# A change to a kernel

A Trainium2 kernel in raw Bass. Each change is traced through the code before it is run; then its result is given, and at the end why.

## The inputs

The reference program's inputs, by name, type and shape:

~~~text
L0_attn_x: float32 [4, 1024, 128]
L0_attn_w_q: float32 [128, 128]
L0_attn_w_k: float32 [128, 128]
L0_attn_w_v: float32 [128, 128]
L0_ffn_wg: float32 [128, 8]
L0_ffn_W: float32 [8, 128, 128]
L0_ffn_b: float32 [8, 128]
L1_attn_Wu: float32 [128, 128]
L1_attn_bu: float32 [128]
L1_attn_Wv: float32 [128, 128]
L1_attn_bv: float32 [128]
L1_attn_W1: float32 [64, 64]
L1_attn_b1: float32 [64]
L1_attn_W2: float32 [64, 64]
L1_attn_b2: float32 [64]
L1_attn_W3: float32 [64, 128]
L1_attn_b3: float32 [128]
L1_attn_Wo: float32 [128, 128]
L1_attn_bo: float32 [128]
L1_ffn_Wg: float32 [128, 8]
L1_ffn_W1: float32 [8, 128, 256]
L1_ffn_b1: float32 [8, 256]
L1_ffn_W2: float32 [8, 256, 128]
L1_ffn_b2: float32 [8, 128]
~~~

## The kernel

This version passes the check below. Parts that the changes do not touch are left out, as marked.

~~~python
from contextlib import ExitStack
import numpy as np
import concourse.bass as bass
from concourse import mybir
F32 = mybir.dt.float32
BF16 = mybir.dt.bfloat16
I32 = mybir.dt.int32
ALU = mybir.AluOpType
ACT = mybir.ActivationFunctionType
X = mybir.AxisListType.X
P = 128
D = 128
B, L = 4, 1024
T = B * L
NT = T // P
J = L // P
E = 8
CAP = T // E
H1 = 256
ROWW = D + 1
SLOTS0 = E * CAP
TILES0 = SLOTS0 // P
UNROLL = 8
HT = NT // 2
# ... lines 25 to 27 left out
FAR = 65536.0
FO = 64
KS = (0, 4, 2, 10, 1, 9, 5, 13)
NC = len(KS)
NFFT = 2 * L
RC = float(np.sqrt(0.5))
TC = float(np.cos(np.pi / 8))
TAU = float(np.tan(np.pi / 8))
HALF = 2
W = (B // HALF) * D
VGW = D + E
SCALE = float(D) ** -0.5
CONST = {}
# ... lines 41 to 48 left out
NCONST = _const_columns()
# ... lines 50 to 72 left out
    iv[0, 1, 0] = (-1.0) ** t
    iv[0, 2, 64:] = 2 * np.cos(th8).T
    iv[0, 3, 64:] = 2 * np.sin(th8).T
    iv[0] /= NFFT
    lay = lambda m: np.ascontiguousarray(m.transpose(2, 0, 1, 3).reshape(P, -1), np.float32)
    return lay(fw), lay(iv)
def rope_tables():
    theta = np.float32(10000.0 ** (-2.0 * (np.arange(D // 2) - 1.0) / D))
    ang = np.arange(L, dtype=np.float32)[:, None] * theta.astype(np.float32)[None, :]
    ang = ang.astype(np.float64)
    co = np.repeat(np.cos(ang), 2, axis=1).T
    si = np.repeat(np.sin(ang), 2, axis=1).T * np.where(np.arange(D) % 2, -1.0, 1.0)[:, None]
    return np.ascontiguousarray(np.stack([co, si], 1).reshape(P, -1), np.float32)
def position_table():
    pos = np.arange(L, dtype=np.float32)[:, None]
    div = np.exp(np.arange(0, FO, 2, dtype=np.float32) * np.float32(-(np.log(np.float32(10000.0)) / np.float32(FO))),
                 dtype=np.float64).astype(np.float32)
    ang = (pos * div.astype(np.float32)).astype(np.float32).astype(np.float64)
    pe = np.zeros((L, FO), np.float32)
    pe[:, 0::2] = np.sin(ang)
    pe[:, 1::2] = np.cos(ang)
    return np.ascontiguousarray(pe.T)
def constants():
    c = np.zeros((P, NCONST), np.float32)
    p = np.arange(P)
    put = lambda name, v: c.__setitem__((slice(None), slice(*CONST[name])), np.broadcast_to(v, (P, CONST[name][1] - CONST[name][0])))
    put("ident", np.eye(P))
    put("before", (p[:, None] < p[None, :]))
    put("mask", np.where(p[None, :] > p[:, None], -1e38, 0.0))
    e = np.arange(E)
    put("rank", E - e)
    put("e_cap", e * CAP)
    put("carry", np.tile(np.arange(NT) > 0, E))
    put("carry_half", np.tile(np.arange(HT) > 0, E))
    t = np.arange(L, dtype=np.float32).reshape(J, P).T
    put("decay", 0.5 * np.exp(np.float32(-0.01) * t))
    put("minus_half", -0.5)
    put("tile_no", np.arange(TILES1H))
    token = np.arange(T).reshape(NT, P).T
    c = c.view(np.int32)
    for name, v in (("token", token), ("token2", 2 * token), ("token2b", 2 * token + 1)):
        c[:, slice(*CONST[name])] = v
    return c.view(np.float32)
R0_REL, R0_OH, R0_CUM = 2, 6, 11
R1_AT, R1_STEPS = 15, 30
R1_REL, R1_M2, R1_OH, R1_CUM = 2, 7, 12, 18
def routing_step(h, step):
    return R1_AT + R1_STEPS * h + step
RAD_F = 22
N_L1W = E + 4
FILT_RADIX_AT, FILT_DFT_AT = 3, 6
SPLIT_AT = 9
GATES_AT = (24, 25, 29)
NORM_AT = {23: [(0, 0), (0, 1)], 24: [(1, 0), (1, 1)], 27: [(2, 0)], 28: [(2, 1)]}
COUNTS_AT = 27
PARTS = (slice(0, 96), slice(32, 64), slice(64, 96), slice(64, 96))
MOE0_FROM = 8
GROUP = CAP // P
ADD_BEFORE_MAX = {22: (4, 8), 23: (12, 16), 25: (20, 24), 29: (24, 28), 31: (28, 30)}
ADD_BEHIND_ROW = {21: (0, 4), 22: (8, 12), 24: (16, 20)}
ROUTING_BEFORE_MAX = {26: 6, 28: 8}
ROUTING_BEHIND_ROW = {26: 6, 27: 10, 28: R1_STEPS}
W_RING = 6
RING_PAIRS = W_RING // 2
W_COLS = H1 + 2 + 3 * D
B1_AT, W2_AT, B2_AT = H1, H1 + 2, H1 + 2 + 2 * D
PAIRS1 = TILES1 // 2
RING = (16, 15)
LAYER_TURNS = 16 * TILES0 // RING[0]
def turn(l, n):
    return 16 * (n // RING[l] + 1) + l * LAYER_TURNS
def projections_at(n):
    at = {1: [(0, 1)]}
    for b in range(1, B):
        at[J * b - 4] = [(b, 0)]
        at[J * b - 2] = [(b, 1)]
    return at.get(n, [])
def gates_at(n):
    return n in GATES_AT
def expert0_at(n):
    return [n - MOE0_FROM] if 0 <= n - MOE0_FROM < E else []
BV_AT, BU_AT, BO_AT = 0, D, 2 * D
NBIAS = 3 * D
PRELUDE = -3
VU_ORDER = (0, 1, 2, 3, 8, 9, 10, 11, 4, 5, 12, 13, 6, 7, 14, 15)
FORWARD_AT, INVERSE_AT, BACK_AT = (None, 4), (0, 8), (14, 21)
RADIX_FIRST = 10
RADIX_AT = {0: 6, 1: 6, 2: 5, 3: 5, 4: 1, 5: 1, 6: 1, 7: 1}
RADIX_AT.update({r: 5 if r in (8, 9, 10, 14, 15, 16) else 4 for r in range(8, 21)})
SUM_AT, SUM_PIECES = 26, 4
SCATTER_IN_PRELUDE, SCATTER_PIECES = 12, 2
NORM_IN_SCATTER = (4, 12)
FIRST_INV_MATS = {3: (0, 1), 5: (2, 3), 14: (4, 5, 6, 7)}
INV_MATS_AFTER, FW_MATS_AFTER = 24, 16
BACK_A_AFTER = 58
ISSUES_APART = 2
ISSUES_APART_IN_ROUNDS = 2
def conv_at(r):
    if r == PRELUDE:
        vu = [("vu", k) for k in range(len(VU_ORDER))]
        return (vu[:5] + [("t", 2 * B - 2), ("t", 2 * B - 1)] + vu[5:8] + [("g", B - 1)] + vu[8:12] + [("rc", 2)] + vu[12:]
                + [("fw", c) for c in range(NC)])
    if FORWARD_AT[1] <= r < FORWARD_AT[1] + NC // 2:
        return [("fw", NC + 2 * (r - FORWARD_AT[1]) + u) for u in range(2)]
    for h in range(HALF):
        at = INVERSE_AT[h]
        if at <= r < at + NC // 2:
            return [("inv", NC * h + 2 * (r - at) + u) for u in range(2)]
        k = r - BACK_AT[h]
        if 0 <= k <= 4:
            return ([("yt", 4 * h + k)] if k < 4 else []) + ([("wo", 4 * h + k - 1)] if k else [])
    return []
def two_layer_kernel(nc, x_in, cst_in, rope_in, fw_in, iv_in, pe_in, wqk_in, wvg_in, w0_in, b0_in,
                     fsmall_in, wv_in, wu_in, wg1_in, bvuo_in, wo_in,
                      w12_in, out):
    ctx = ExitStack()
    with ctx:
        def sb(name, shape, dt=F32):
            return ctx.enter_context(nc.sbuf_tensor(name, shape, dt))
        def ps(name, shape):
            return ctx.enter_context(nc.psum_tensor(name, shape, F32))
        def sem(name):
            return ctx.enter_context(nc.semaphore(name))
        slots0 = nc.dram_tensor("slots0", (SLOTS0, ROWW), F32, kind="Internal").ap()
        slots1 = nc.dram_tensor("slots1", (SLOTS1, ROWW), F32, kind="Internal").ap()
        moe0 = nc.dram_tensor("moe0", (T, D), F32, kind="Internal").ap()
        moe1 = nc.dram_tensor("moe1", (2 * T, D), F32, kind="Internal").ap()
        xres = sb("xres", [P, NT, D])
        row = sb("row", [P, NT, ROWW])
        xT = sb("xT", [P, T])
        cst = sb("cst", [P, NCONST])
        identb = sb("identb", [P, P], BF16)
        beforeb = sb("beforeb", [P, P], BF16)
        maskb = sb("maskb", [P, P], BF16)
        onesb = sb("onesb", [P, P], BF16)
        w0 = sb("w0", [P, E, D])
        bias = sb("bias", [P, NBIAS])
        biasb = sb("biasb", [P, NBIAS], BF16)
        pickb = sb("pickb", [P, P], BF16)
        w12 = sb("w12", [P, E, W_COLS])
        ring = sb("ring", [P, W_RING * W_COLS])
        wv = sb("wv", [P, D])
        wu = sb("wu", [P, D])
        wg1 = sb("wg1", [P, E])
# ... lines 217 to 254 left out
        WORK = 17408
        work = sb("work", [P, WORK])
        place = [0]
        def part(n, shape=None, **kw):
            a = work[:, place[0]:place[0] + n]
            place[0] += n
            assert place[0] <= WORK
            return a.rearrange(shape, **kw) if shape else a
# ... lines 263 to 302 left out
        S = [ps(f"psS{n}", [P, 2, 512]) for n in range(2)]
        TP = [ps(f"psT{n}", [P, 512]) for n in range(2)]
        O = [ps(f"psO{n}", [P, 512]) for n in range(2)]
        SB = [S[0][:, 0, :], S[0][:, 1, :], S[1][:, 0, :], S[1][:, 1, :]]
        def col(name, shape=None, **kw):
            a = cst[:, CONST[name][0]:CONST[name][1]]
            return a.rearrange(shape, **kw) if shape else a
        def table(k, half=None):
            a = tables[:, k, :, :].rearrange("p e i -> p (e i)")
            return (a if half is None else a[:, 0:E * HT]).rearrange("p (e i) -> p e i", e=E)
        def logits(half=None):
            a = lg[:, :, :].rearrange("p e i -> p (e i)")
            return (a if half is None else a[:, E * HT * half:E * HT * (half + 1)]).rearrange("p (e i) -> p e i", e=E)
        def one_hots(half=None):
            a = ohb[:, :, :].rearrange("p e i -> p (e i)")
            return a if half is None else a[:, 0:E * HT]
        REL, SCORE, EXPL, OH1, OH2, CUM = range(6)
        def ei(a):
            return a[:, :, :].rearrange("p e i -> p i e")
        def flat(a):
            return a[:, :, :].rearrange("p e i -> p (e i)")
        def over_e(a, n=NT):
            return a[:, 0:n].unsqueeze(1).to_broadcast([P, E, n])
        def over_i(name, n=NT):
            return col(name).unsqueeze(2).to_broadcast([P, E, n])
# ... lines 328 to 374 left out
        rope_done = sem("rope_done")
        s_full = sem("s_full")
        max_done = sem("max_done")
        exp_done = sem("exp_done")
        bias_done = sem("bias_done")
        pt_full = sem("pt_full")
        pt_act = sem("pt_act")
        pt_dve = sem("pt_dve")
        o_full = sem("o_full")
        rrec_done = sem("rrec_done")
        o_done = sem("o_done")
        xs_loaded = [sem(f"xs_loaded{m}") for m in range(RING[0])]
        sent_back = [sem(f"sent_back{m}") for m in range(RING[0])]
        e_t = [sem(f"e_t{l}") for l in range(2)]
        e_xT = [sem(f"e_xT{l}") for l in range(2)]
        e_y = [sem(f"e_y{l}") for l in range(2)]
        e_ys = [sem(f"e_ys{l}") for l in range(2)]
        e_w = sem("e_w")
        e_h = sem("e_h")
        e_ha = sem("e_ha")
        y0_loaded = [sem(f"y0_loaded{g}") for g in range(B)]
        y0_used = sem("y0_used")
        uvg_full = sem("uvg_full")
        uv_taken = sem("uv_taken")
        g_full = sem("g_full")
        lg1_done = sem("lg1_done")
        slot1_ready = sem("slot1_ready")
        expert_ready = sem("expert_ready")
        sent1 = [sem(f"sent1_{n}") for n in range(3)]
        ids2_done = sem("ids2_done")
        rad = sem("rad")
        x_full = sem("x_full")
        pmul = sem("pmul")
        x_free = sem("x_free")
        y_ready = sem("y_ready")
        b_full = sem("b_full")
        b_free = sem("b_free")
        conv_done = sem("conv_done")
        yt_full = sem("yt_full")
        yt_free = sem("yt_free")
        wo_full = sem("wo_full")
        wo_done = sem("wo_done")
        back_a_loaded = [sem(f"back_a_loaded{b}") for b in range(2)]
        back_loaded = [sem(f"back_loaded{n}") for n in range(NT // 8)]
        gated2 = sem("gated2")
        sums_a = sem("sums_a")
        out_a = sem("out_a")
        out_ready = sem("out_ready")
        stored = sem("stored")
        issued = sem("issued")
        T_USES, O_USES = [], []
        for n in range(NT):
            T_USES += [("p", n, c) for c in range((n % J + 4) // 4)]
            if n == FILT_RADIX_AT - 1:
                T_USES += [("h", 0), ("h", 1)]
            if n in (FILT_DFT_AT, FILT_DFT_AT + 1):
                T_USES += [("f", 2 * (n - FILT_DFT_AT) + u) for u in range(2)]
            if n:
                O_USES.append(("o", n - 1))
            T_USES += [("x", e) for e in expert0_at(n)]
            O_USES += [("y", e) for e in expert0_at(n - 1)]
            if gates_at(n):
                g = GATES_AT.index(n)
                T_USES += [("t", 2 * g), ("t", 2 * g + 1)]
                O_USES.append(("g", g))
            if n == COUNTS_AT:
                O_USES.append(("c", 1))
        O_USES.append(("o", NT - 1))
        T_AT = {use: u for u, use in enumerate(T_USES)}
        O_AT = {use: u for u, use in enumerate(O_USES)}
        SECOND = [n for n in range(NT) if n % J >= 4]
        def t_bank(*use):
            return TP[T_AT[use] % 2]
        def o_bank(*use):
            return O[O_AT[use] % 2]
        def pt_full_at(n, c):
            return sum(use[0] == "p" for use in T_USES[:T_AT[("p", n, c)] + 1])
        def wait_emptied(eng, uses, u):
            if u < 2:
                return
            kind, n, *c = uses[u - 2]
            if kind == "p":
                eng.wait_ge(*((pt_dve, SECOND.index(n) + 1) if c[0] else (pt_act, n + 1)))
            elif kind == "c":
                eng.wait_ge(rt, routing_step(n - 1, R1_CUM))
            else:
                if kind == "t":
                    n += 2 * B
                if kind == "h":
                    n = 4 * n + 3
                eng.wait_ge({"h": filt_v_done, "x": e_xT[0], "f": fs_free, "t": tr_free, "g": lg1_done, "o": o_done, "y": e_ys[0]}[kind], n + 1)
        C_USES = [use for r in range(PRELUDE, PAIRS1) for use in conv_at(r)]
        C_AT = {use: u for u, use in enumerate(C_USES)}
        def c_bank(*use):
            return SB[C_AT[use] % 4]
        def wait_c_emptied(eng, *use):
            if C_AT[use] < 4:
                return
            kind, n = C_USES[C_AT[use] - 4]
            if kind == "rc":
                eng.wait_ge(rt, routing_step(n - 1, R1_CUM))
            else:
                done = {"vu": uv_taken, "t": tr_free, "g": lg1_done, "fw": x_free, "inv": b_free, "yt": yt_free, "wo": wo_done}
                eng.wait_ge(done[kind], n + 1 + (2 * B if kind == "t" else 0))
        S_USES = [("pr", 0), ("pr", 1), ("s", 0)]
        for n in range(NT):
            for b, h in projections_at(n):
                S_USES += [("pr", 4 * b + 2 * h + u) for u in range(2)]
            if n + 1 < NT:
                S_USES.append(("s", n + 1))
        LAST_S, seen = {}, {}
        for use in S_USES:
            slot = use[1] % 2 if use[0] == "s" else (use[1] + 1) % 2
            LAST_S[use] = seen.get(slot)
            seen[slot] = use
        def wait_sent_back(eng, l, n):
            eng.wait_ge(sent_back[n % RING[l]], turn(l, n))
        def radix_forward(eng, steps, count, v, a, pm_, ej_, uv_):
            tt, stt = eng.tensor_tensor, eng.scalar_tensor_tensor
            def did(ins):
                ins.then_inc(steps, 1)
                count[0] += 1
                return count[0]
            def after(step):
                eng.wait_ge(steps, step)
# ... lines 500 to 571 left out
            def fill_slots(l, dst, n):
                for i in range(0, n, 8):
                    sp.dma_start(dst[i * P:(i + 8) * P, :].rearrange("(i p) w -> p i w", p=P),
                                 xs[:, :, :]).then_inc(slots_filled[l], 16)
# ... lines 576 to 580 left out
            def load_rows(l, src, n):
                m = n % RING[l]
                if n >= RING[l]:
                    wait_sent_back(sp, l, n - RING[l])
                sp.dma_start(row_slots[l][m], src[n * P:(n + 1) * P, :]).then_inc(xs_loaded[m], 16)
# ... lines 586 to 601 left out
            def wait_sent1(h):
                for s, n in zip(sent1, (HT // 2, HT // 2, HT)):
                    sp.wait_ge(s, 16 * n * (h + 1))
            def load_mats(c, src):
                sp.dma_start(mats[:, c, :, :], src[:, c * 4 * P:(c + 1) * 4 * P]).then_inc(mats_loaded[c], 16)
            def inverse_mats(h, c):
                sp.wait_ge(x_full, NC * h + c + 1)
                load_mats(c, iv_in)
# ... lines 610 to 643 left out
        def _(pool):
# ... lines 645 to 650 left out
            pool.tensor_copy(ids, col("token").bitcast(I32)).then_inc(ids_done, 1)
            def inverse_std(k, a=0, n=J):
                g = slice(J * (k % B) + a, J * (k % B) + a + n)
                pool.wait_ge(aggr_done, J * k + a + n)
                pool.tensor_scalar(veps[:, g], mv[:, g, 1], 1e-5, None, ALU.add).then_inc(veps_done, n)
                pool.wait_ge(veps_done, J * k + a + n)
                pool.tensor_tensor(rstd[:, g], veps[:, g], col("minus_half")[:, 0:n], ALU.pow).then_inc(rstd_done, n)
            n_issued = [0]
            def after_issue(apart=ISSUES_APART):
                n_issued[0] += 1
                if n_issued[0] % apart == 0:
                    pool.wait_ge(issued, n_issued[0])
            def dispatch(h, k, i):
                i += HT * h
                pool.indirect_dma_start(slots1[:, :], bass.IndirectOffsetOnAxis(ap=(slot1, slot2)[k][:, i:i + 1], axis=0),
                                        row[:, i, :], None, bounds_check=SLOTS1 - 1, oob_is_err=False,
                                        engine_sem=issued).then_inc(sent1[2 if k else i % HT // 8], 16)
                after_issue(ISSUES_APART_IN_ROUNDS if h else ISSUES_APART)
            def second_ids(h, g):
                at = slice(HT * h + 8 * g, HT * h + 8 * g + 8)
                pool.wait_ge(sent1[g], 16 * HT // 2 * (h + 1))
                pool.tensor_copy(ids[:, at], col("token2b").bitcast(I32)[:, at]).then_inc(ids_done, 1)
            def scatter_rows(dst, slots, bound, done):
                for i in range(NT):
                    pool.indirect_dma_start(dst[:, :], bass.IndirectOffsetOnAxis(ap=slots[:, i:i + 1], axis=0),
                                            row[:, i, :], None, bounds_check=bound, oob_is_err=False,
                                            engine_sem=issued).then_inc(done, 16)
                    after_issue()
            def send_back(l, n, dst, bound):
                m = n % RING[l]
                pool.wait_ge(e_ys[l], n // 2 + 1 if l else n // GROUP + 1)
                pool.wait_ge(xs_loaded[m], turn(l, n))
                pool.indirect_dma_start(
                    dst[:, :], bass.IndirectOffsetOnAxis(ap=row_slots[l][m][:, D:ROWW].bitcast(I32), axis=0),
                    ys[:, n % UNROLL, :], None, bounds_check=bound, oob_is_err=False,
                    engine_sem=issued).then_inc(sent_back[m], 16)
                after_issue(ISSUES_APART_IN_ROUNDS if l else ISSUES_APART)
            n_pool = [0]
            def times_x_plus_x(t):
                for op in (ALU.mult, ALU.add):
                    pool.tensor_tensor(t[0:FO, :], t[0:FO, :], hx[0:FO, :], op).then_inc(f_pool, 1)
                    n_pool[0] += 1
                    if op == ALU.mult:
                        pool.wait_ge(f_pool, n_pool[0])
            def filter_cubic(k):
                pool.wait_ge(f_act, 3 * k + 2)
                times_x_plus_x(ht)
            def filter_gelu(k):
                pool.wait_ge(f_act, 3 * k + 3)
                times_x_plus_x(hg)
            inverse_std(0)
            inverse_std(1)
            filter_cubic(0)
            inverse_std(2)
            inverse_std(3)
            filter_gelu(0)
            filter_cubic(1)
            filter_gelu(1)
            pool.wait_ge(xn_done, NT)
            pool.wait_ge(ids_done, 1)
            pool.wait_ge(slots_filled[0], 16 * TILES0 // 8)
            pool.wait_ge(slot0_ready, 1)
            scatter_rows(slots0, slot0, SLOTS0 - 1, sent0)
            pool.wait_ge(moe0_filled, 16 * NT // 8)
            for k in range(TILES0):
                send_back(0, k, moe0, T - 1)
            pool.wait_ge(sent0, 16 * NT)
            pool.tensor_copy(ids, col("token2").bitcast(I32)).then_inc(ids_done, 1)
            for g in range(B - 1):
                tiles = slice(J * g, J * g + J)
                inverse_std(B + g)
                pool.wait_ge(rstd_done, J * (B + g + 1))
                pool.tensor_tensor(nbias[:, tiles], mv[:, tiles, 0], rstd[:, tiles], ALU.mult).then_inc(neg_done, 1)
                pool.wait_ge(neg_done, g + 1)
                pool.tensor_scalar(nbias[:, tiles], nbias[:, tiles], -1.0, None, ALU.mult).then_inc(nbias_done, 1)
            pool.wait_ge(ids_done, 2)
            pool.wait_ge(xn_done, NT + NT // 2)
            pool.wait_ge(slots_filled[1], 16 * TILES1 // 8)
            pool.wait_ge(slot1_ready, 2)
            for i in range(HT):
                if i in NORM_IN_SCATTER:
                    inverse_std(2 * B - 1, J // 2 * NORM_IN_SCATTER.index(i), J // 2)
                dispatch(0, 0, i)
            for g in range(2):
                second_ids(0, g)
            pool.wait_ge(ids_done, 4)
            for i in range(HT):
                dispatch(0, 1, i)
            second_half = [(0, i) for i in range(HT)] + [(1, i) for i in range(HT)]
            def dispatch_second(j):
                k, i = second_half[j]
                if k and i == 0:
                    for g in range(2):
                        second_ids(1, g)
                    pool.wait_ge(ids_done, 6)
                dispatch(1, k, i)
            pool.wait_ge(xn_done, 2 * NT)
            pool.wait_ge(slot1_ready, 4)
            for j in range(SCATTER_IN_PRELUDE):
                dispatch_second(j)
            for p in range(PAIRS1):
                for n in (2 * p, 2 * p + 1):
                    send_back(1, n, moe1, 2 * T - 1)
                for j in range(SCATTER_PIECES):
                    at = SCATTER_IN_PRELUDE + SCATTER_PIECES * p + j
                    if at < 2 * HT:
                        dispatch_second(at)
        @block.scalar
        def _(act):
            act.dma_start(fw_small[0:FO + 1, :], fsmall_in).then_inc(filt_loaded, 16)
            act.dma_start(pe_sb[0:FO, :], pe_in).then_inc(filt_loaded, 16)
            act.wait_ge(cst_loaded, 16)
            for o, name in ((identb, "ident"), (beforeb, "before"), (maskb, "mask")):
                act.activation(o[:, :], col(name), ACT.Copy).then_inc(casts_done, 1)
            def take_transposes(k0):
                for u in range(2):
                    act.wait_ge(tr_full, k0 + u + 1)
                    act.activation(xT[:, 512 * ((k0 + u) % 8):512 * ((k0 + u) % 8) + 512], TP[u][:, :],
                                   ACT.Copy).then_inc(tr_free, 1)
            def take_values(g):
                take_transposes(2 * g)
                for u in range(4):
                    n = 4 * g + u
                    i = 2 * n
                    act.wait_ge(vg_full, n + 1)
                    pv = O[n % 2][:, 0:2 * VGW].rearrange("p (i w) -> p i w", w=VGW)
                    act.activation(vsb[:, i:i + 2, :], pv[:, :, 0:D], ACT.Copy)
                    act.activation(lg[:, :, i:i + 2].rearrange("p e i -> p i e"), pv[:, :, D:VGW],
                                   ACT.Copy).then_inc(vg_free, 1)
            def filter_layer(k):
                act.wait_ge(f_full, k + 1)
                act.activation(hx[0:FO, :], S[k][0:FO, :, :].rearrange("p a m -> p (a m)"), ACT.Identity,
                               bias=(f1b, f2b)[k], scale=(1.0, 0.5)[k]).then_inc(f_act, 1)
                act.wait_ge(f_act, 3 * k + 1)
                act.activation(ht[0:FO, :], hx[0:FO, :], ACT.Square, scale=float(np.sqrt(0.044715))).then_inc(f_act, 1)
            def filter_tanh(k):
                act.wait_ge(f_pool, 4 * k + 2)
                act.activation(hg[0:FO, :], ht[0:FO, :], ACT.Tanh, scale=float(np.sqrt(2 / np.pi))).then_inc(f_act, 1)
            act.wait_ge(filt_loaded, 32)
            filter_layer(0)
# ... lines 791 to 797 left out
            def filter_values():
                act.wait_ge(f_full, 3)
                for j in range(J):
                    act.activation(filt_v[:, j, :], t_bank("h", j // 4)[:, (j % 4) * D:(j % 4) * D + D], ACT.Copy,
                                   scale=col("decay")[:, j:j + 1]).then_inc(filt_v_done, 1)
            def filter_spectrum(u):
                act.wait_ge(fs_full, u + 1)
                act.activation(hspec[:, 2 * u:2 * u + 2, :, :].rearrange("p c a d -> p (c a d)"),
                               t_bank("f", u)[:, :], ACT.Copy).then_inc(fs_free, 1)
            def filter_class0():
                act.wait_ge(fs_free, 4)
# ... lines 809 to 812 left out
                act.activation(hspec0[0:1, 1, :, :], hspec0[0:1, 1, :, :], ACT.Copy, scale=0.0).then_inc(hspec_done, 1)
                act.activation(hspec0[0:1, 0, 1, :], hspec[0:1, 0, 1, :], ACT.Copy).then_inc(hspec_done, 1)
            def split_bias(k):
                act.wait_ge(bias_loaded, 16)
                if k:
                    act.wait_ge(split_sub, k)
                act.activation(biasb[PARTS[k], :], bias[PARTS[k], :], ACT.Copy).then_inc(split_done, 1)
            def exp_rows(n):
                i = n % J
                act.wait_ge(bias_done, n + 1)
                if n >= 2:
                    act.wait_ge(pt_full, pt_full_at(n - 2, (i - 2) % J // 4))
                act.activation(prob[n % 2][:, 0:(i + 1) * P],
                               S[n % 2][:, :, :].rearrange("p a m -> p (a m)")[:, 0:(i + 1) * P], ACT.Exp,
                               bias=negmax[:, n:n + 1], scale=SCALE,
                               accum_out=rsum[:, n:n + 1]).then_inc(exp_done, 1)
            def take_pt(n):
                act.wait_ge(pt_full, pt_full_at(n, 0))
                if n >= 2:
                    act.wait_ge(o_full, n - 1)
                k = min(4, n % J + 1)
                act.activation(pT[n % 2][:, 0:k, :].rearrange("p j q -> p (j q)"), t_bank("p", n, 0)[:, 0:k * P],
                               ACT.Copy).then_inc(pt_act, 1)
            def norm_rows(g, part):
                act.wait_ge(nbias_done, g + 1)
                for i in range(J * g + 4 * part, J * g + 4 * part + 4):
                    act.activation(row[:, i, 0:D], xres[:, i, :], ACT.Identity, bias=nbias[:, i:i + 1],
                                   scale=rstd[:, i:i + 1]).then_inc(xn_done, 1)
            def take_transposed(u, bank):
                act.wait_ge(tr_full, 2 * B + u + 1)
                act.activation(xT[:, 512 * u:512 * u + 512], bank[:, :], ACT.Copy).then_inc(tr_free, 1)
            def take_gates(g, bank):
                act.wait_ge(g_full, g + 1)
                act.activation(ei(logits(g // 2))[:, J * (g % 2):J * (g % 2) + J, :],
                               bank[:, 0:J * E].rearrange("p (i e) -> p i e", e=E), ACT.Copy).then_inc(lg1_done, 1)
            def routing_exp(h):
                act.wait_ge(rt, routing_step(h, R1_REL))
                act.activation(flat(table(EXPL, h)), flat(table(REL, h)), ACT.Exp).then_inc(rt_exp, 1)
            def second_exp(h):
                act.wait_ge(rt, routing_step(h, R1_M2))
                act.activation(em2[:, 0:HT], m2[:, 0:HT], ACT.Exp).then_inc(rt_exp, 1)
            def copy_weights(p):
                act.wait_ge(expert_ready, 1 + 2 * p // TILES1H)
                if p >= RING_PAIRS:
                    act.wait_ge(e_ys[1], p - RING_PAIRS + 1)
                for t in range(2):
                    n = 2 * p + t
                    e = act.value_load(expert[0:1, n:n + 1], min_val=0, max_val=E - 1)
                    act.activation(pair_w[p % RING_PAIRS][:, t, :],
                                   w12[:, bass.ds(e, 1), :].rearrange("p e h -> p (e h)"), ACT.Copy).then_inc(e_w, 1)
            exp_rows(0)
            for n in range(NT):
                take_pt(n)
                if n + 1 < NT:
                    exp_rows(n + 1)
                if n == FILT_RADIX_AT - 1:
                    filter_values()
                if n in (FILT_DFT_AT, FILT_DFT_AT + 1):
                    for u in range(2):
                        filter_spectrum(2 * (n - FILT_DFT_AT) + u)
                if n == FILT_DFT_AT + 2:
                    filter_class0()
                if 0 <= n - SPLIT_AT < 2 * len(PARTS) and (n - SPLIT_AT) % 2 == 0:
                    split_bias((n - SPLIT_AT) // 2)
                for g, part in NORM_AT.get(n, []):
                    norm_rows(g, part)
                if gates_at(n):
                    g = GATES_AT.index(n)
                    for u in (2 * g, 2 * g + 1):
                        take_transposed(u, t_bank("t", u))
                    take_gates(g, o_bank("g", g))
                if n == COUNTS_AT - 1:
                    routing_exp(0)
                if n == COUNTS_AT:
                    second_exp(0)
                for e in expert0_at(n):
                    act.wait_ge(e_t[0], e + 1)
                    if e >= 2:
                        act.wait_ge(e_y[0], e - 1)
                    act.activation(xsT0[e % 2], t_bank("x", e)[:, :], ACT.Copy).then_inc(e_xT[0], 1)
            def take_projection(u):
                act.wait_ge(uvg_full, u + 1)
                if u == 8:
                    act.wait_ge(y0_used, NT)
                unit = VU_ORDER[u]
                q = unit % 8
                b, j = divmod(4 * q, J)
                o = vv[b // 2][:, j:j + 4, (b % 2) * D:(b % 2 + 1) * D] if unit < 8 else uu[:, 4 * q:4 * q + 4, :]
                act.activation(o, c_bank("vu", u).rearrange("p (t d) -> p t d", d=D), ACT.Copy).then_inc(uv_taken, 1)
            def take_inverse(v):
                act.wait_ge(b_full, v + 1)
                act.activation(spec[v // NC][:, v % NC, :, :].rearrange("p a w -> p (a w)"),
                               c_bank("inv", v), ACT.Copy).then_inc(b_free, 1)
            def take_y(q):
                act.wait_ge(yt_full, q + 1)
                act.activation(yT[:, 512 * q:512 * q + 512], c_bank("yt", q), ACT.Copy).then_inc(yt_free, 1)
            def take_rows(p):
                act.wait_ge(e_t[1], p + 1)
                if p >= 2:
                    act.wait_ge(e_h, p - 1)
                act.activation(xsT[:, p % 2, :], TP[0][:, 0:2 * P], ACT.Copy).then_inc(e_xT[1], 1)
            def hidden(p):
                act.wait_ge(e_h, p + 1)
                if p:
                    act.wait_ge(e_y[1], p)
                for k in range(4):
                    last = act.activation(hT[:, k, :], TP[1][:, k * P:(k + 1) * P], ACT.Relu,
                                          bias=pair_w[p % RING_PAIRS][:, k // 2, B1_AT + k % 2:B1_AT + k % 2 + 1])
                last.then_inc(e_ha, 1)
            act.wait_ge(y0_used, (B - 1) * J)
            for r in range(PRELUDE, PAIRS1):
                if 0 <= r + 2 < PAIRS1:
                    copy_weights(r + 2)
                for kind, k in conv_at(r):
                    if kind == "vu":
                        take_projection(k)
                    if kind == "t":
                        take_transposed(k, c_bank("t", k))
                    if kind == "g":
                        take_gates(k, c_bank("g", k))
                        routing_exp(1)
                    if kind == "rc":
# ... lines 935 to 951 left out
        def _(pe):
            def mm(o, lhsT, rhs, start=True, stop=True):
                return pe.matmul(o, lhsT, rhs, start=start, stop=stop)
# ... lines 955 to 974 left out
            def routing_counts(k, bank):
                half = k - 1 if k else None
                pe.wait_ge(rt, routing_step(half, R1_OH) if k else R0_OH)
                n = E * (HT if k else NT)
                mm(bank[:, 0:n], beforeb[:, :], one_hots(half))
                mm(bank[:, n:2 * n], onesb[:, :], one_hots(half)).then_inc(rt_mm, 1)
            def filter_layer(k):
                if k:
                    pe.wait_ge(f_pool, 4 * k)
                if k < 2:
                    for h in range(2):
                        r = (pe_sb[0:FO, :], hg[0:FO, :])[k][:, 512 * h:512 * h + 512]
                        last = mm(S[k][0:FO, h, :], (f1w, f2w)[k], r)
                else:
                    pe.wait_ge(twos_done, 1)
                    for j in range(J):
                        if j % 4 == 0:
                            wait_emptied(pe, T_USES, T_AT[("h", j // 4)])
                        last = mm(t_bank("h", j // 4)[:, (j % 4) * P:(j % 4) * P + P], hg[0:FO + 1, j * P:(j + 1) * P], f3w)
                last.then_inc(f_full, 1)
            def dft(o, a, c, s):
                for n in range(2):
                    mm(o[n], mats[:, c, 2 * n, :], a[:, 0, :], stop=False)
                    last = mm(o[n], mats[:, c, 2 * n + 1, :], a[:, 1, :], start=False)
                last.then_inc(s, 1) if s else None
            def filter_spectrum(u):
                pe.wait_ge(fw_loaded, 16)
                pe.wait_ge(rad_f, RAD_F)
                wait_emptied(pe, T_USES, T_AT[("f", u)])
                for c in (2 * u, 2 * u + 1):
                    o = t_bank("f", u)[:, 256 * (c % 2):256 * (c % 2) + 256].rearrange("p (a w) -> p a w", a=2)
                    dft([o[:, 0, :], o[:, 1, :]], filt_spec[:, c, :, :], c, fs_full if c % 2 else None)
            def project(b, h):
                for u in (2 * h, 2 * h + 1):
                    n = 4 * b + u
                    slot = S[(n + 1) % 2]
                    wait_scores_bank(("pr", n))
                    for a in range(2):
                        last = mm(slot[:, a, :], wqk[:, 2 * (u % 2) + a, :],
                                  xT[:, b * L + 512 * (u // 2):b * L + 512 * (u // 2) + 512])
                    last.then_inc(pr_full, 1)
            def scores(n):
                b, i = n // J, n % J
                wait_scores_bank(("s", n))
                pe.wait_ge(rope_done, 4 * b + (2 if i < 4 else 4))
                q = qk[b % 2][:, 0, i * P:(i + 1) * P]
                for c in range((i + 4) // 4):
                    w = min(512, (i + 1) * P - 512 * c)
                    diagonal = c == i // 4
                    last = mm(S[n % 2][:, c, 0:w], q, qk[b % 2][:, 1, 512 * c:512 * c + w], stop=not diagonal)
                    if diagonal:
                        last = mm(S[n % 2][:, c, w - P:w], identb[:, :], maskb[:, :], start=False)
                last.then_inc(s_full, 1)
            def wait_scores_bank(use):
                before = LAST_S[use]
                if before is not None:
                    kind, n = before
                    pe.wait_ge(*((rope_mul, 2 * n + 2) if kind == "pr" else (exp_done, n + 1)))
            def transpose_probs(n):
                i = n % J
                pe.wait_ge(exp_done, n + 1)
                for c in range((i + 4) // 4):
                    wait_emptied(pe, T_USES, T_AT[("p", n, c)])
                    for j in range(4 * c, min(4 * c + 4, i + 1)):
                        last = pe.transpose(t_bank("p", n, c)[:, (j - 4 * c) * P:(j - 4 * c + 1) * P],
                                            prob[n % 2][:, j * P:(j + 1) * P], ident)
                    last.then_inc(pt_full, 1)
            def weigh_values(n):
# ... lines 1043 to 1045 left out
                for j in range(i + 1):
                    if j == 4:
                        pe.wait_ge(pt_dve, SECOND.index(n) + 1)
                    last = mm(o_bank("o", n)[:, 0:D], pT[n % 2][:, j, :], vsb[:, b * J + j, :], start=j == 0, stop=j == i)
                last.then_inc(o_full, 1)
            def transpose_norms(u, bank):
                for q in range(4):
                    pe.wait_ge(xn_done, NT + 4 * u + q + 1)
                    last = pe.transpose(bank[:, q * P:(q + 1) * P], row[:, 4 * u + q, 0:D], ident)
                last.then_inc(tr_full, 1)
            def gates(g, bank):
                pe.wait_ge(l1_w_loaded, 16 * N_L1W)
                for i in range(J * g, J * g + J):
                    pe.wait_ge(tr_free, 2 * B + i // 4 + 1)
                    last = mm(bank[:, (i % J) * E:(i % J) * E + E], xT[:, i * P:(i + 1) * P], wg1[:, :])
                last.then_inc(g_full, 1)
            def expert0_rows(e):
                wait_emptied(pe, T_USES, T_AT[("x", e)])
                for t in range(GROUP):
                    k = GROUP * e + t
                    pe.wait_ge(xs_loaded[k % RING[0]], turn(0, k))
                    last = pe.transpose(t_bank("x", e)[:, t * P:(t + 1) * P], row_slots[0][k % RING[0]][:, 0:D], ident)
                last.then_inc(e_t[0], 1)
            def expert0_out(e):
                pe.wait_ge(moe0_w_loaded, 32)
                pe.wait_ge(e_xT[0], e + 1)
                wait_emptied(pe, O_USES, O_AT[("y", e)])
                for t in range(GROUP):
                    last = mm(o_bank("y", e)[:, t * D:(t + 1) * D], xsT0[e % 2][:, t * P:(t + 1) * P], w0[:, e, :])
                last.then_inc(e_y[0], 1)
            pe.wait_ge(filt_loaded, 32)
            filter_layer(0)
            pe.wait_ge(cst_loaded, 16)
            pe.wait_ge(w_a_loaded, 16)
            for g in range(B):
                transpose_tokens(g)
                values_and_gates(g)
            pe.wait_ge(casts_done, 3)
            pe.wait_ge(ones_done, 2)
            filter_layer(1)
            pe.wait_ge(vg_free, 16)
            routing_counts(0, O[0])
            pe.wait_ge(rope_loaded, 32)
            pe.wait_ge(f_act, 4)
            project(0, 0)
            pe.wait_ge(rt, R0_CUM)
            scores(0)
            for n in range(NT):
                for b, h in projections_at(n):
                    project(b, h)
                if n + 1 < NT:
                    scores(n + 1)
                transpose_probs(n)
                if n == FILT_RADIX_AT - 1:
                    filter_layer(2)
                if n in (FILT_DFT_AT, FILT_DFT_AT + 1):
                    for u in range(2):
                        filter_spectrum(2 * (n - FILT_DFT_AT) + u)
                if n:
                    weigh_values(n - 1)
                for e in expert0_at(n):
                    expert0_rows(e)
                for e in expert0_at(n - 1):
                    expert0_out(e)
                if gates_at(n):
                    g = GATES_AT.index(n)
                    for u in (2 * g, 2 * g + 1):
                        wait_emptied(pe, T_USES, T_AT[("t", u)])
                        transpose_norms(u, t_bank("t", u))
                    wait_emptied(pe, O_USES, O_AT[("g", g)])
                    gates(g, o_bank("g", g))
                if n == COUNTS_AT:
                    wait_emptied(pe, O_USES, O_AT[("c", 1)])
                    routing_counts(1, o_bank("c", 1))
            weigh_values(NT - 1)
            def project_vu(u):
                wait_c_emptied(pe, "vu", u)
                unit = VU_ORDER[u]
                o = c_bank("vu", u)
                for t in range(4):
                    i = 4 * (unit % 8) + t
                    mm(o[:, t * D:(t + 1) * D], pickb[0:96, :], biasb[0:96, (BV_AT, BU_AT)[unit // 8]:(BV_AT, BU_AT)[unit // 8] + D],
                       stop=False)
                    last = mm(o[:, t * D:(t + 1) * D], xT[:, i * P:(i + 1) * P], (wv, wu)[unit // 8][:, :], start=False)
                last.then_inc(uvg_full, 1)
            pe.wait_ge(exp_done, NT)
            pe.wait_ge(split_done, len(PARTS))
            pe.wait_ge(pick_done, 4)
            def forward(u):
                if u % NC == 0:
                    pe.wait_ge(rad, RAD_F * (u // NC + 1))
                pe.wait_ge(*((mats_loaded[u % NC], 32) if u >= NC else (fw_loaded, 16)))
                wait_c_emptied(pe, "fw", u)
                o = c_bank("fw", u)
                dft([o[:, 0:W], o[:, W:2 * W]], spec[u // NC][:, u % NC, :, :], u % NC, x_full)
            def inverse(v):
                hf, c = divmod(v, NC)
                pe.wait_ge(y_ready, v + 1)
                pe.wait_ge(mats_loaded[c], (16, 48)[hf])
                wait_c_emptied(pe, "inv", v)
                o = c_bank("inv", v)
                dft([o[:, 0:W], o[:, W:2 * W]], spec[hf][:, c, :, :], c, b_full)
            def transpose_y(q):
                if q % 4 == 0:
                    pe.wait_ge(conv_done, 2 * (q // 4) + 2)
                wait_c_emptied(pe, "yt", q)
                for t in range(4):
                    b, j = divmod(4 * q + t, J)
                    last = pe.transpose(c_bank("yt", q)[:, t * P:(t + 1) * P],
                                        vv[b // 2][:, j, (b % 2) * D:(b % 2 + 1) * D], ident)
                last.then_inc(yt_full, 1)
            def project_y(q):
                pe.wait_ge(yt_free, q + 1)
                wait_c_emptied(pe, "wo", q)
                for t in range(4):
                    i = 4 * q + t
                    o = c_bank("wo", q)[:, t * D:(t + 1) * D]
                    mm(o, pickb[0:96, :], biasb[0:96, BO_AT:BO_AT + D], stop=False)
                    last = mm(o, yT[:, i * P:(i + 1) * P], wo[:, :], start=False)
                last.then_inc(wo_full, 1)
            def expert_rows(p):
# ... lines 1167 to 1223 left out
        def _(dve):
# ... lines 1225 to 1234 left out
            def norm_rows(k, a=0, n=J):
                g = k % B
                dve.wait_ge(rstd_done, J * k + a + n)
                for i in range(J * g + a, J * g + a + n):
                    ts(row[:, i, 0:D], xres[:, i, :], mv[:, i, 0:1], rstd[:, i:i + 1], ALU.subtract,
                       ALU.mult).then_inc(xn_done, 1)
            def norms(k0):
                norm_stats(k0)
                for k in range(k0 + 1, k0 + B):
                    norm_stats(k)
                    norm_rows(k - 1)
                norm_rows(k0 + B - 1)
            n_rt = [0]
            def rstep(ins):
                ins.then_inc(rt, 1)
                n_rt[0] += 1
                yield
                dve.wait_ge(rt, n_rt[0])
            def best_expert(half, n):
                src, rel, score = logits(half), table(REL, half), table(SCORE, half)
                yield from rstep(dve.tensor_reduce(m1[:, 0:n], ei(src), X, ALU.max))
                yield from rstep(tt(rel[:, :, :], src[:, :, :], over_e(m1, n), ALU.subtract))
                yield from rstep(stt(score[:, :, :], rel[:, :, :], 0.0, over_i("rank", n), ALU.is_ge, ALU.mult))
                yield from rstep(dve.tensor_reduce(best[:, 0:n], ei(score), X, ALU.max))
                yield from rstep(tt(table(OH1, half)[:, :, :], score[:, :, :], over_e(best, n), ALU.is_equal))
            def inverse_sum(half, n, gate):
                yield from rstep(dve.tensor_reduce(best[:, 0:n], ei(table(EXPL, half)), X, ALU.add))
                yield from rstep(dve.reciprocal(gate, best[:, 0:n]))
            def earlier_tokens(k, half, n, bank):
                cum, score = flat(table(CUM, half)), flat(table(SCORE, half))
                dve.wait_ge(rt_mm, k + 1)
                before, total = bank[:, 0:E * n], bank[:, E * n:2 * E * n]
                yield from rstep(dve.tensor_tensor_scan(cum, col("carry_half" if k else "carry"), total, 0.0, ALU.mult, ALU.add))
                yield from rstep(tt(score, cum, total, ALU.subtract))
                yield from rstep(tt(score, score, before, ALU.add))
# ... lines 1270 to 1319 left out
            def take(steps, count):
                for _ in range(count):
                    next(steps, None)
            def finish(steps):
                for _ in steps:
                    pass
            n_rad = [0]
            def did(ins):
                ins.then_inc(rad, 1)
                n_rad[0] += 1
                return n_rad[0]
            def after(step):
                dve.wait_ge(rad, step)
# ... lines 1333 to 1412 left out
                def add(n):
                    u = n % 4
                    dve.wait_ge(rope_mul, 2 * (n + 1))
                    o = qk[b % 2][:, u % 2, 512 * (u // 2):512 * (u // 2) + 512]
                    tt(o, o, rtmp[:, n % 2, :], ALU.add).then_inc(rope_done, 1)
# ... lines 1418 to 1436 left out
            def take_pt(n):
                if n not in SECOND:
                    return
                dve.wait_ge(pt_full, pt_full_at(n, 1))
                dve.wait_ge(o_full, n - 1)
                k = n % J + 1 - 4
                dve.tensor_copy(pT[n % 2][:, 4:4 + k, :].rearrange("p j q -> p (j q)"),
                                t_bank("p", n, 1)[:, 0:k * P]).then_inc(pt_dve, 1)
            def attention_row(n):
                dve.wait_ge(o_full, n + 1)
                dve.wait_ge(rrec_done, n + 1)
                stt(xres[:, n, :], o_bank("o", n)[:, 0:D], rrec[:, n:n + 1], xres[:, n, :], ALU.mult,
                    ALU.add).then_inc(o_done, 1)
# ... lines 1450 to 1456 left out
            def add_experts(i):
                g, j = divmod(i, J)
                dve.wait_ge(y0_loaded[g], 16)
                dve.wait_ge(o_done, i + 1)
                stt(xres[:, i, :], y0_groups[g][:, j, :], gate0[:, i:i + 1], xres[:, i, :], ALU.mult, ALU.add).then_inc(y0_used, 1)
            def tile_stats(i):
                dve.wait_ge(y0_used, i + 1)
                dve.bn_stats(stats[:, i, :], xres[:, i, :]).then_inc(stats_done, 1)
            def tile_aggr(i):
                dve.wait_ge(stats_done, NT + i + 1)
                dve.bn_aggr(mv[:, i, :], stats[:, i, :]).then_inc(aggr_done, 1)
            def add_tiles(first, end):
                for stage in (add_experts, tile_stats, tile_aggr):
                    for i in range(first, end):
                        stage(i)
# ... lines 1472 to 1476 left out
            for n in range(NT):
                for b, h in projections_at(n):
                    rotate(b, h)
                if n == FILT_RADIX_AT:
                    dve.wait_ge(filt_v_done, J)
                if n in ADD_BEFORE_MAX:
                    add_tiles(*ADD_BEFORE_MAX[n])
                take(first_routing, ROUTING_BEFORE_MAX.get(n, 0))
                if n + 1 < NT:
                    row_max(n + 1)
# ... lines 1487 to 1498 left out
                for e in expert0_at(n - 1):
                    dve.wait_ge(moe0_w_loaded, 32)
                    expert0_bias(e)
                if n in ADD_BEHIND_ROW:
                    add_tiles(*ADD_BEHIND_ROW[n])
                take(first_routing, ROUTING_BEHIND_ROW.get(n, 0))
                if n == NT - 1:
                    norm_rows(2 * B - 1, 0, J // 2)
# ... lines 1507 to 1554 left out
            def add_y(q):
                dve.wait_ge(wo_full, q + 1)
                r_ = xres[:, 4 * q:4 * q + 4, :]
                tt(r_, c_bank("wo", q).rearrange("p (t d) -> p t d", d=D), r_, ALU.add).then_inc(wo_done, 1)
# ... lines 1559 to 1600 left out
def kernel(**inputs):
# ... lines 1602 to 1635 left out
    for name, v in args.items():
        v = np.ascontiguousarray(v)
        arrays[f"in_{name}"] = v
        aps.append(nc.dram_tensor(f"in_{name}", v.shape, mybir.dt.from_np(v.dtype), kind="ExternalInput").ap())
    aps.append(nc.dram_tensor("out", (B, L, D), F32, kind="ExternalOutput").ap())
# ... lines 1641 to 1643 left out
~~~

## The check

Each version is built for the chip and then run in the instruction-level simulator with its race detector on. The run must end, and the outputs must be finite and agree with the reference within bounds. A version can fail by a data race, a semaphore race, a deadlock, NaN or inf, wrong values, a read of memory that it has not written, or a refusal by the build. The simulator fills memory that was never written with NaN and refuses most reads of bytes that still belong to an earlier tile.

## Change 1, to the kernel above

~~~diff
--- before.py
+++ after.py
@@ -122,16 +122,17 @@
 N_L1W = E + 4
 FILT_RADIX_AT, FILT_DFT_AT = 3, 6
 SPLIT_AT = 9
-GATES_AT = (24, 25, 29)
-NORM_AT = {23: [(0, 0), (0, 1)], 24: [(1, 0), (1, 1)], 27: [(2, 0)], 28: [(2, 1)]}
-COUNTS_AT = 27
+TOKENS_AT = (23, 24, 29)
+GATES_AT = (23, 24, 29)
+NORM_AT = {22: [(0, 0), (0, 1)], 23: [(1, 0), (1, 1)], 28: [(2, 0), (2, 1)]}
+COUNTS_AT = 25
 PARTS = (slice(0, 96), slice(32, 64), slice(64, 96), slice(64, 96))
 MOE0_FROM = 8
 GROUP = CAP // P
-ADD_BEFORE_MAX = {22: (4, 8), 23: (12, 16), 25: (20, 24), 29: (24, 28), 31: (28, 30)}
-ADD_BEHIND_ROW = {21: (0, 4), 22: (8, 12), 24: (16, 20)}
-ROUTING_BEFORE_MAX = {26: 6, 28: 8}
-ROUTING_BEHIND_ROW = {26: 6, 27: 10, 28: R1_STEPS}
+ADD_BEFORE_MAX = {22: (8, 16), 27: (20, 24), 29: (24, 28), 31: (28, 30)}
+ADD_BEHIND_ROW = {21: (0, 8), 26: (16, 20)}
+ROUTING_BEFORE_MAX = {26: R1_STEPS}
+ROUTING_BEHIND_ROW = {24: 12, 25: 10}
 W_RING = 6
 RING_PAIRS = W_RING // 2
 W_COLS = H1 + 2 + 3 * D
@@ -160,8 +161,8 @@
 RADIX_AT = {0: 6, 1: 6, 2: 5, 3: 5, 4: 1, 5: 1, 6: 1, 7: 1}
 RADIX_AT.update({r: 5 if r in (8, 9, 10, 14, 15, 16) else 4 for r in range(8, 21)})
 SUM_AT, SUM_PIECES = 26, 4
-SCATTER_IN_PRELUDE, SCATTER_PIECES = 12, 2
-NORM_IN_SCATTER = (4, 12)
+SCATTER_IN_PRELUDE, SCATTER_PIECES = 20, 2
+NORM_IN_SCATTER = (6, 14, 24)
 FIRST_INV_MATS = {3: (0, 1), 5: (2, 3), 14: (4, 5, 6, 7)}
 INV_MATS_AFTER, FW_MATS_AFTER = 24, 16
 BACK_A_AFTER = 58
@@ -424,6 +425,8 @@
         issued = sem("issued")
         T_USES, O_USES = [], []
         for n in range(NT):
+            if n in TOKENS_AT:
+                T_USES += [("t", 2 * TOKENS_AT.index(n) + u) for u in range(2)]
             T_USES += [("p", n, c) for c in range((n % J + 4) // 4)]
             if n == FILT_RADIX_AT - 1:
                 T_USES += [("h", 0), ("h", 1)]
@@ -435,7 +438,6 @@
             O_USES += [("y", e) for e in expert0_at(n - 1)]
             if gates_at(n):
                 g = GATES_AT.index(n)
-                T_USES += [("t", 2 * g), ("t", 2 * g + 1)]
                 O_USES.append(("g", g))
             if n == COUNTS_AT:
                 O_USES.append(("c", 1))
@@ -716,20 +718,24 @@
                 send_back(0, k, moe0, T - 1)
             pool.wait_ge(sent0, 16 * NT)
             pool.tensor_copy(ids, col("token2").bitcast(I32)).then_inc(ids_done, 1)
-            for g in range(B - 1):
+            def second_norm(g):
                 tiles = slice(J * g, J * g + J)
                 inverse_std(B + g)
                 pool.wait_ge(rstd_done, J * (B + g + 1))
                 pool.tensor_tensor(nbias[:, tiles], mv[:, tiles, 0], rstd[:, tiles], ALU.mult).then_inc(neg_done, 1)
                 pool.wait_ge(neg_done, g + 1)
                 pool.tensor_scalar(nbias[:, tiles], nbias[:, tiles], -1.0, None, ALU.mult).then_inc(nbias_done, 1)
+            second_norm(0)
+            second_norm(1)
             pool.wait_ge(ids_done, 2)
             pool.wait_ge(xn_done, NT + NT // 2)
             pool.wait_ge(slots_filled[1], 16 * TILES1 // 8)
             pool.wait_ge(slot1_ready, 2)
             for i in range(HT):
-                if i in NORM_IN_SCATTER:
-                    inverse_std(2 * B - 1, J // 2 * NORM_IN_SCATTER.index(i), J // 2)
+                if i == NORM_IN_SCATTER[0]:
+                    second_norm(2)
+                if i in NORM_IN_SCATTER[1:]:
+                    inverse_std(2 * B - 1, J // 2 * (NORM_IN_SCATTER.index(i) - 1), J // 2)
                 dispatch(0, 0, i)
             for g in range(2):
                 second_ids(0, g)
@@ -862,6 +868,10 @@
                                    w12[:, bass.ds(e, 1), :].rearrange("p e h -> p (e h)"), ACT.Copy).then_inc(e_w, 1)
             exp_rows(0)
             for n in range(NT):
+                if n in TOKENS_AT:
+                    g = TOKENS_AT.index(n)
+                    for u in (2 * g, 2 * g + 1):
+                        take_transposed(u, t_bank("t", u))
                 take_pt(n)
                 if n + 1 < NT:
                     exp_rows(n + 1)
@@ -878,8 +888,6 @@
                     norm_rows(g, part)
                 if gates_at(n):
                     g = GATES_AT.index(n)
-                    for u in (2 * g, 2 * g + 1):
-                        take_transposed(u, t_bank("t", u))
                     take_gates(g, o_bank("g", g))
                 if n == COUNTS_AT - 1:
                     routing_exp(0)
@@ -1095,6 +1103,11 @@
                     project(b, h)
                 if n + 1 < NT:
                     scores(n + 1)
+                if n in TOKENS_AT:
+                    g = TOKENS_AT.index(n)
+                    for u in (2 * g, 2 * g + 1):
+                        wait_emptied(pe, T_USES, T_AT[("t", u)])
+                        transpose_norms(u, t_bank("t", u))
                 transpose_probs(n)
                 if n == FILT_RADIX_AT - 1:
                     filter_layer(2)
@@ -1109,9 +1122,6 @@
                     expert0_out(e)
                 if gates_at(n):
                     g = GATES_AT.index(n)
-                    for u in (2 * g, 2 * g + 1):
-                        wait_emptied(pe, T_USES, T_AT[("t", u)])
-                        transpose_norms(u, t_bank("t", u))
                     wait_emptied(pe, O_USES, O_AT[("g", g)])
                     gates(g, o_bank("g", g))
                 if n == COUNTS_AT:
~~~

### Trace

1. The diff, in order.
 - Constants: tokens are transposed at turns 23, 24, 29; gates at 23, 24, 29; second-layer norms at 22, 23, 28; counts at 25. The add and routing schedules move with them.
 - `SCATTER_IN_PRELUDE` goes 12 to 20, and `NORM_IN_SCATTER` becomes (6, 14, 24).
 - `T_USES`: the `("t", ...)` entries move ahead of the turn's `("p", ...)`.
 - Pool: `second_norm(0)` and `(1)` run first, `second_norm(2)` inside the first scatter at i = 6, and the two halves of `inverse_std(7)` at i = 14 and 24.
 - ACT: `take_transposed` moves before `take_pt`. PE: `transpose_norms` moves before `transpose_probs`.

2. Does the order of T banks agree across engines? PE at turn 23 issues t0, t1, then p(23,0), p(23,1), as `T_USES` lists them. t0 follows p(22,0) by two and waits `pt_act` 23. t1 waits `pt_dve` for row 22. p(23,0) waits `tr_free` 9, which ACT gives at the top of turn 23. At turn 24 the list is t2, t3, p(24,0); p(25,0) waits for t3, which is `tr_free` 12. ACT takes both token banks before `take_pt` and so meets PE's order. The banks close.

3. Are the norms ready? PE at turn 23 waits `xn_done` up to 32 + 8 = 40. ACT makes these rows at turn 22 after `nbias_done` 1. Pool needs `aggr_done` 40, given by DVE's `(0, 8)` behind row 21. Turn 24 needs `xn_done` 48; its rows come at ACT turn 23, from DVE's `(8, 16)` before the maximum at turn 22. PE issues `scores(n + 1)` before the token transposes, so `row_max` and `exp_rows` are not held behind them. The first two groups close.

4. Can `second_norm(2)` inside the scatter deadlock? Its dispatches start after `slot1_ready` 2. DVE takes 12 routing steps at turn 24, 10 at 25 and the rest before the maximum at 26. ACT's `routing_exp(0)` is at turn 24 and `second_exp(0)` at 25; PE's counts are at 25 and wait for step 12. These keep the old distances from `COUNTS_AT`. The body of `routing1` is left out, but the old schedule also had all 30 steps issued before the maximum one turn after the counts. At i = 6 Pool waits `aggr_done` 56, which DVE finishes at turn 27. ACT needs `nbias_done` 3 at turn 28, and PE needs `xn_done` 56 at 29. At i = 14 Pool needs `aggr_done` 60 (turn 29), and DVE reads that `rstd` at turn 31. i = 24 is below `HT`, but needs `HT` above 24: `HT = NT // 2` = 16.

5. Step 4's last figure needs resolving. T = 4096, so NT = 32 and HT = 16, and `for i in range(HT)` runs 0 to 15. The entries 6 and 14 are met; 24 is never met. The second half, `inverse_std(7, 4, 4)`, is therefore never issued: `NORM_IN_SCATTER.index(24) - 1` is never evaluated in this loop. In the old code, (4, 12) were both below 16.

6. Is the missing half supplied elsewhere? `inverse_std` is called on Pool for k = 0 to 3, then through `second_norm` for k = 4, 5, 6, and in the scatter loop for k = 7. Pool's printed text from `inverse_std(0)` to its end has no other call. Its unprinted lines stand before the function is defined. So `rstd_done` receives 32 for layer 0, 24 for groups 0 to 2, and 4 for the first half of the last group: 60 in all.

7. Who waits for more than 60? DVE's printed tail at turn NT - 1 calls `norm_rows(2 * B - 1, 0, J // 2)`, which waits 8·7 + 0 + 4 = 60 and gives `xn_done` 32 + 24 + 4 = 60. The other half is in the left-out lines; `dve.wait_ge(rstd_done, J * k + a + n)` would ask 64. Whatever those lines hold, Pool itself waits `pool.wait_ge(xn_done, 2 * NT)`, 64, before the second scatter, and PE's `transpose_norms(7, ...)` in the prelude waits 32 + 28 + 3 + 1 = 64.
 - ACT's `norm_rows` calls come only from `NORM_AT`: groups 0, 1, 2, which is 24 rows.
 - DVE's `norm_rows` for group 3, tiles 28 to 31, needs `rstd_done` 64, which never arrives.
 - So `xn_done` stops at 60 and the last four rows are never normalised. PE stops in `transpose_norms(7)`, ACT behind `tr_full`, and Pool at `xn_done` 64.

8. Could an increment of another kind raise `rstd_done` past 60? The only printed increment is `.then_inc(rstd_done, n)` in `inverse_std`, with n the tile count. Every printed Pool call was counted in step 6. A semaphore cannot pass its wait without increments; the Trainium skill's page on debugging hangs names an unsatisfiable semaphore wait as a usual cause of a hang. This suspicion runs through to failure.

9. Does `SCATTER_IN_PRELUDE` = 20 add its own fault? `second_half` has 32 entries; j = 16 to 19 are (1, 0) to (1, 3), now issued before any layer-1 `send_back`. They increment `sent1[2]`, on which `wait_sent1(0)` asks 16·16 = 256. `second_ids` waits only `sent1[0]` and `sent1[1]`, and `issued` follows issue, not landing. The Trainium skill's DMA page warns that two transfers in flight on one semaphore can satisfy a count before the first has landed. With 12, these four were issued at rounds p = 2 and 3, after `send_back` had waited on `e_ys[1]`. The new order loses that. This is a suspicion of a semaphore race, but Pool reaches j = 0 only after `xn_done` 64, so the four are never issued.

10. Remaining places. O banks: the order is o22, g0, o23, g1, o24, c1, o25, o26. o26 waits for the counts at `routing_step(0, R1_CUM)` = 33, issued by DVE at turn 25. `xT`: columns 0 to 2047 are overwritten at turns 23 and 24, while the last projection, batch 3 at turn 22, reads from 3072 on. Both close.

11. Weighing. The unmet entry 24 in a loop of 16 trips is certain on every schedule and comes first: the last half group's `rstd` is never made, `xn_done` stays short of 64, and Pool, PE and DVE wait for ever. The `sent1[2]` suspicion lies behind that point and is not reached. The forecast is a deadlock.

Verdict before the run: it deadlocks (chance of passing: 2 in 100).

### Result

The version deadlocked.

~~~text
DeadlockException: Deadlock detected!
simulate(): machine quiescent with 60 timeline(s) still parked — deadlock:
  core 0 I-177: parked on SemWait { wait: SyncWait { sync_type: semaphore, id: 227, ant_name: Some("x_full"), wait_mode: sem_ge_imm, wait_value: Some(1), wait_reg: None }, receive_overhead_ns: 0 }
  core 0 I-1843: parked on SemWait { wait: SyncWait { sync_type: semaphore, id: 134, ant_name: Some("tr_full"), wait_mode: sem_ge_imm, wait_value: Some(16), wait_reg: None }, receive_overhead_ns: 8 }
  core 0 I-4791: parked on SemWait { wait: SyncWait { sync_type: semaphore, id: 133, ant_name: Some("xn_done"), wait_mode: sem_ge_imm, wait_value: Some(61), wait_reg: None }, receive_overhead_ns: 29 }
[cut]
~~~

## Trying a fix

Steps 5 to 7 found it: `xn_done` 61 is PE's first row of `transpose_norms(7)`, `tr_full` 16 ACT's take behind it, `x_full` 1 SP's first inverse matrix. Entry 24 belongs to the second 16 dispatches, `HT + i`. Step 9's `sent1[2]` doubt also gets a wait.

~~~diff
--- before.py
+++ after.py
@@ -742,4 +742,6 @@
             pool.wait_ge(ids_done, 4)
             for i in range(HT):
+                if HT + i in NORM_IN_SCATTER:
+                    inverse_std(2 * B - 1, J // 2 * (NORM_IN_SCATTER.index(HT + i) - 1), J // 2)
                 dispatch(0, 1, i)
             second_half = [(0, i) for i in range(HT)] + [(1, i) for i in range(HT)]
@@ -750,4 +752,5 @@
                         second_ids(1, g)
                     pool.wait_ge(ids_done, 6)
+                    pool.wait_ge(sent1[2], 16 * HT)
                 dispatch(1, k, i)
             pool.wait_ge(xn_done, 2 * NT)
~~~

At i = 8 of the second loop Pool makes the last four `rstd` columns, so `rstd_done` and then likely `xn_done` reach 64. The added wait for `sent1[2]` at 256 counts only half 0's sixteen scatters, already issued, so it cannot deadlock, and it orders half 1's increments behind those that `wait_sent1(0)` counts. The remaining risk is a race in left-out lines under the moved routing and adds. Chance of passing: 83 in 100.

The patched version passed the check.

The patched version passes, so the missing half group was the fault that stopped the run; it was not run on a chip. The first hunk cures it. The second, tested only together with it, holds (1, 0) until half 0's `sent1[2]` scatters land. Its need is not shown. That "`x_full` 1" is "SP's first inverse matrix" is only likely, since the calls of `inverse_mats` are left out. Entry 15 in place of 24 would also lie inside the first loop, but it was not run.

## Why change 1 failed

The rule comes from the code: a wait for at least a count needs increments that the program issues, and a trip number tested in a loop issues its work only if the loop reaches it. Before the change both entries, 4 and 12, lay below `HT`. A chip would hang too; the Trainium skill's page on debugging hangs lists unsatisfiable semaphore waits as a cause.

The trace in hindsight. The forecast was right, by the true cause. Step 5 decided it, with steps 6 and 7 following the shortfall.

Step 1 is false in "at i = 14 and 24": the loop ends at i = 15, so the second half is never reached. Step 4 is false in "i = 24 is below `HT`": `HT` is 16. Step 5 corrects both.

Step 3 is false in that `exp_rows` is "not held behind" the token transposes: at such a turn ACT runs `take_transposed`, which waits for `tr_full`, before `exp_rows(n + 1)`. This closes no cycle, since ACT makes the rows that those transposes read at the turn before. Step 10 is false in "reads from 3072 on": the projection at turn 22 is `(3, 1)`, which reads columns 3584 to 4095. The columns still do not overlap.

Step 9's `sent1[2]` doubt was not reached in the failing run. By the rule for counted waits, half 1's increments are safe when ordered after the wait or after the increments that it counted. The patched version gives the second order on Pool. Its pass does not show that the order was missing.

To carry over. When a change moves work to trip numbers tested inside a loop, compare every number with the loop's range, then recount the semaphore that the moved work feeds against its largest wait.
